# A change to a kernel

A Trainium2 kernel in Tile. Each change is traced through the code before it is run; then its result is given, and at the end why.

## The inputs

From the reference program:

~~~python
kernel_name = 'mk_conv_attn_hybrid_d2_conv_nchw256_b1f00c'
~~~

The reference program's inputs, by name, type and shape:

~~~text
x: float32 [4, 256, 64, 64]
L0_conv_w_in: float32 [256, 256]
L0_conv_w_out: float32 [256, 256]
L0_conv_w_gate: float32 [256, 256]
L0_conv_b_gate: float32 [256]
L0_conv_ln_g: float32 [256]
L0_conv_ln_b: float32 [256]
L0_conv_m_in_w: float32 [1024, 256]
L0_conv_m_conv_w: float32 [512, 4]
L0_conv_m_conv_b: float32 [512]
L0_conv_m_xproj_w: float32 [48, 512]
L0_conv_m_dt_w: float32 [512, 16]
L0_conv_m_dt_b: float32 [512]
L0_conv_m_Alog: float32 [512, 16]
L0_conv_m_D: float32 [512]
L0_conv_m_out_w: float32 [256, 512]
L1_attn_W_in: float32 [1160, 256]
L1_attn_conv_w: float32 [640, 4]
L1_attn_conv_b: float32 [640]
L1_attn_dt_bias: float32 [8]
L1_attn_A_log: float32 [8]
L1_attn_Dp: float32 [8]
L1_attn_gnorm_w: float32 [512]
L1_attn_norm_w: float32 [256]
L1_attn_W_out: float32 [256, 512]
L1_ffn_gate_w: float32 [256, 8]
L1_ffn_gate_b: float32 [8]
L1_ffn_w1: float32 [8, 256, 1024]
L1_ffn_b1: float32 [8, 1024]
L1_ffn_w2: float32 [8, 1024, 256]
L1_ffn_b2: float32 [8, 256]
~~~

## The kernel

This version passes the check below. Parts that the changes do not touch are left out, as marked.

~~~python
from bisect import insort
from contextlib import ExitStack
from heapq import heappop, heappush
import numpy as np
import concourse.bass as bass
import concourse.tile as tile
from concourse import mybir
from concourse.masks import make_identity
from concourse._compat import with_exitstack
F32 = mybir.dt.float32
U32 = mybir.dt.uint32
AF = mybir.ActivationFunctionType
ALU = mybir.AluOpType
AX = mybir.AxisListType
PSUM = bass.MemoryType.PSUM
DRAM = bass.MemoryType.DRAM
P = 128
T = 256
Q = 128
NS = T // Q
C = 256
DI = 512
KC = C // P
KD = DI // P
NST = 16
SQ = 4
R = P // SQ
NG = DI // R
DTR = 16
NH = 8
HD = 64
N2 = 64
TAPS = 4
DTK = 32
NE = 8
FF = 1024
KF = FF // P
FRONT0 = -25
MID0 = -16
TAIL, SSD, BACK = 18, 29, 37
AHEAD = 4
SHIFT = {}
TOK = 4
ROW = TOK + C
class Part:
    def __init__(self, root, steps, like, box):
        self.root, self.steps, self.like, self.box = root, steps, like, box
    @property
    def shape(self):
        return self.like.shape
    def _then(self, step, like, box=None):
        return Part(self.root, self.steps + (step,), like, box or self.box)
    def __getitem__(self, key):
        keys = key if isinstance(key, tuple) else (key,)
        box = None
        if not self.steps:
            box, dim = [], 0
            for k in keys:
                if k is None:
                    continue
                n = self.like.shape[dim]
                dim += 1
                lo, hi, step = k.indices(n) if isinstance(k, slice) else (k, k + 1, 1)
                box.append((lo, hi))
            box = tuple(box)
        return self._then(lambda t: t[key], self.like[key], box)
    def to_broadcast(self, shape):
        return self._then(lambda t: t.to_broadcast(shape), np.broadcast_to(self.like, shape))
    def partition_broadcast(self, n):
        return self._then(lambda t: t.partition_broadcast(n), np.broadcast_to(self.like[None], (n, *self.like.shape)))
    def rearrange(self, how, **sizes):
        return self._then(lambda t: t.rearrange(how, **sizes), self.like)
    def flat(self):
        names = " ".join("abcd"[: len(self.shape) - 1])
        like = np.broadcast_to(self.like.flat[0], (self.shape[0], self.like.size // self.shape[0]))
        return self._then(lambda t: t.rearrange(f"p {names} -> p ({names})"), like)
    def place(self):
        t = self.root.place()
        for step in self.steps:
            t = step(t)
        return t
    def meets(self, box):
        return all(a[0] < b[1] and b[0] < a[1] for a, b in zip(self.box or (), box or ()))
class Root:
    def __init__(self, ring, depth, make, psum):
        self.ring, self.depth, self.make, self.psum = ring, depth, make, psum
        self.tile = self.first = None
        self.seen = []
        self.left = 0
        self.until = 0.0
        self.begun = ring is None
        self.lasting = False
    def place(self):
        if self.tile is None:
            self.tile = self.make()
        return self.tile
class Op:
    def __init__(self, seq, engine, slot, step):
        self.seq, self.engine, self.slot, self.step = seq, engine, slot, step
        self.calls, self.weight, self.lag = [], 0.0, 0.0
        self.port = self.scan = self.ride = self.any_set = False
        self.set = None
        self.behind = self.issued = None
        self.deps, self.users, self.roots = set(), [], []
        self.start = self.end = None
def placed(v):
    return v.place() if isinstance(v, Part) else v
class Plan:
    SIGNAL = {"DVE": 0.13, "ACT": 0.19, "PE": 0.21, "POOL": 0.12}
    BEHIND = {"DVE": .17, "ACT": 0.14, "PE": 0.0, "POOL": 0.13}
    LANES = 8
    SPARE = {}
    PATIENCE = 4.0
    def __init__(self, tc):
        self.tc, self.nc = tc, tc.nc
        self.ops = []
        self.slot(0)
        self.open = None
        self.scans = []
    def tile(self, make, shape, ring, depth, psum=False):
        return Part(Root(ring, depth, make, psum), (), np.broadcast_to(np.float32(0), shape), None)
    def fixed(self, ap):
        p = Part(Root(None, 0, None, False), (), np.broadcast_to(np.float32(0), ap.shape), None)
        p.root.tile = ap
        return p
    def slot(self, n, step=0):
        self.now, self.step = n + step, step
    def note(self, engine, weight, f, args, kw, outs, ins, join=None, lag=0.0, port=False, ride=False):
        op = self.ops[-1] if join is not None and self.open == (join, self.now) else None
        if op is None:
            op = Op(len(self.ops), engine, self.now, self.step)
            self.ops.append(op)
        self.open = (join, self.now) if join is not None else None
        op.calls.append((f, args, kw))
        op.weight += weight
        op.lag = max(op.lag, lag)
        op.port, op.ride = op.port or port, op.ride or ride
        for parts, writes in ((ins, False), (outs, True)):
            for p in parts:
                if not isinstance(p, Part):
                    continue
                root = p.root
                if root not in op.roots:
                    op.roots.append(root)
                    root.left += 1
                    root.first = root.first or op
                for other, wrote, box in root.seen:
                    if other is not op and (writes or wrote) and p.meets(box):
                        op.deps.add(other)
                if writes and p.box is None:
                    root.seen.clear()
                if not root.lasting:
                    root.seen.append((op, writes, p.box))
        return op
    @staticmethod
    def width(p):
        n = 1
        for d in p.shape[1:]:
            n *= d
        return n
    @staticmethod
    def on_sbuf(p):
        return not (isinstance(p, Part) and p.root.psum) and not isinstance(p, (int, float)) and p is not None
    def mm(self, out, left, right, **kw):
        rows, n = out.shape[0], self.width(right)
        w = max(0.224, n / 592) if rows > 64 else max(0.12, n / 1100) if rows > 32 else max(0.15, n / 1500)
        self.note("PE", w, self.nc.tensor.matmul, (out, left, right), kw, (out,), (left, right), join=out.root)
    def transpose(self, out, src, ident):
        w = 0.11 if src.shape[0] > 64 else 0.2
        self.note("PE", w, self.nc.tensor.transpose, (out, src, ident), {}, (out,), (src,), join=out.root)
    def act(self, out, src, func, **kw):
        aps = sum(isinstance(v, Part) or hasattr(v, "ap") for v in kw.values())
        w = 0.06 + self.width(out) / 1130 + 0.09 * aps
        op = self.note("ACT", w, self.nc.scalar.activation, (out, src, func), kw, (out,), (src, *kw.values()))
        op.any_set = func in (AF.Identity, AF.Copy)
    def copy(self, out, src):
        op = self.note("ACT", 0.05 + self.width(out) / 1200, self.nc.scalar.copy, (out, src), {}, (out,), (src,))
        op.any_set = True
    def acts(self, calls):
        ops = []
        for n, f, args, out, src in calls:
            op = self.note("ACT", n, f, args, {}, (out,) if out is not None else (), (src,))
            op.set = ops
            if ops:
                ops[0].deps |= op.deps
                op.deps = {ops[-1]}
            ops.append(op)
        ops[0].deps -= set(ops)
    def dve(self, name, *args, **kw):
        out, *rest = (*args, *kw.values())
        tensors = [a for a in rest if isinstance(a, Part) or hasattr(a, "ap")]
        n = max(self.width(a) for a in (out, *tensors))
        port = len([a for a in tensors if self.on_sbuf(a) and self.width(a) > 1]) > 1
        if name == "tensor_tensor_scan":
            n, port = 2 * n, False
        op = self.note("DVE", (0.06 if n > 4 else 0.1) + n / 960, getattr(self.nc.vector, name), args, kw, (out,), rest, port=port)
        op.scan = name == "tensor_tensor_scan"
        if op.scan:
            self.scans.append(op)
    def tt(self, out, a, b, op):
        self.dve("tensor_tensor", out, a, b, op)
    def gps(self, name, *args, ride=False, **kw):
        w = 0.15 + self.width(args[0]) * 2.1e-3
        f = getattr(self.nc.gpsimd, name)
        self.note("POOL", w, f, args, kw, (args[0],), args[1:], port=True, ride=ride)
    def dma(self, engine, out, src, lag=None, also=None):
        f = (self.nc.scalar if engine == "ACT" else self.nc.sync).dma_start
        if lag is None:
            lag = 3.5 + out.shape[0] * self.width(out) * 4e-6 / 0.37
        return self.note(engine, 0.47, f, (out, src), {}, (out, also), (src,), lag=lag)
    def scatter(self, out, rows, src, bound):
        def f(out, rows, src):
            return self.nc.gpsimd.indirect_dma_start(
                out=out,
                out_offset=bass.IndirectOffsetOnAxis(ap=rows, axis=0),
                in_=src,
                in_offset=None,
                bounds_check=bound,
                oob_is_err=False,
            )
        self.note("POOL", 1.4, f, (out, rows, src), {}, (out,), (rows, src), lag=4.0)
    def order(self):
        engines = ("PE", "DVE", "ACT", "POOL", "SP")
        for op in self.ops:
            op.missing = len(op.deps)
            for d in op.deps:
                d.users.append(op)
            op.ready = 0.0
        waiting = {e: [] for e in engines}
        could = {e: [] for e in engines}
        free = dict.fromkeys(engines, 0.0)
        port = {"DVE": 0.0, "POOL": 0.0}
        rings, queues, events = {}, {}, [0.0]
        for op in sorted(self.ops, key=lambda o: (o.slot, o.seq), reverse=True):
            for root in op.roots:
                if not root.begun and op is root.first:
                    queues.setdefault(root.ring, []).append(root)
        for op in self.ops:
            if not op.missing:
                heappush(waiting[op.engine], (0.0, op.seq, op))
        lanes, landings = ("SP",), []
        done = 0
        scan = before = last = shared = None
        in_set = None
        def room(op, now):
            for root in op.roots:
                if not root.begun:
                    ring, queue = rings.setdefault(root.ring, []), queues[root.ring]
                    ring[:] = [o for o in ring if o.left or o.until > now]
                    while queue[-1].begun:
                        queue.pop()
                    if len(ring) + (queue[-1] is not root) * self.SPARE.get(root.ring, root.depth) >= root.depth:
                        return False
            return True
        while done < len(self.ops):
            if not events:
                left = [o for o in self.ops if o.start is None and not o.missing][:20]
                raise RuntimeError("no order: " + str([(o.engine, o.slot, [r.ring for r in o.roots]) for o in left]))
            now = heappop(events)
            while events and events[0] <= now:
                heappop(events)
            for e in engines:
                while waiting[e] and waiting[e][0][0] <= now:
                    _, _, op = heappop(waiting[e])
                    insort(could[e], (op.slot, op.seq, op))
                if free[e] > now or e in lanes and len(landings) >= self.LANES and landings[-self.LANES] > now:
                    continue
                for i, (_, _, op) in enumerate(could[e]):
                    if e == "ACT" and in_set and not (op.any_set or op.set is in_set):
                        continue
                    if op.ride and not (scan and now - scan.start < 0.2) and now - op.ready < self.PATIENCE:
                        continue
                    if op.port and port["DVE" if e == "POOL" else "POOL"] > now:
                        continue
                    if room(op, now):
                        break
                else:
                    continue
                del could[e][i]
                for root in op.roots:
                    if not root.begun:
                        root.begun = True
                        rings[root.ring].append(root)
                if op.set:
                    in_set = op.set if op is not op.set[-1] else None
                op.start, op.end = now, now + op.weight + op.lag
                free[e] = now + op.weight
                heappush(events, free[e])
                if e in lanes:
                    landings.append(op.end)
                    heappush(events, op.end)
                if op.port:
                    port[e] = free[e]
                if e == "DVE":
                    scan = op if op.scan else None
                    before, last = last, op
                    if op.port:
                        shared = op
                elif op.ride:
                    op.behind = before if scan and now - scan.start < 0.2 else shared
                for root in op.roots:
                    root.left -= 1
                    root.until = max(root.until, op.end + (0.06 if op.lag else self.SIGNAL[e]))
                    if not root.left:
                        heappush(events, root.until)
                for u in op.users:
                    u.missing -= 1
                    late = op.end + (0.06 if op.lag else (self.BEHIND if u.engine == e else self.SIGNAL)[e])
                    u.ready = max(u.ready, late)
                    if u.ride and not u.missing:
                        heappush(events, u.ready + self.PATIENCE)
                    if not u.missing:
                        heappush(waiting[u.engine], (u.ready, u.seq, u))
                        heappush(events, u.ready)
                done += 1
        return sorted(self.ops, key=lambda o: (o.start, o.seq))
    def issue(self):
        for op in self.order():
            for f, args, kw in op.calls:
                op.issued = f(*map(placed, args), **{k: placed(v) for k, v in kw.items()})
            if op.behind is not None:
                self.tc.add_manual_dep(
                    op.issued.ins,
                    op.behind.issued.ins.name,
                    mybir.DependencyInfo(mybir.DependencyClass.Sync, mybir.DependencyReason.DATA),
                    reason="behind what would share the port",
                )
@with_exitstack
def tile_conv_attn_hybrid(ctx: ExitStack, tc: tile.TileContext, a: dict, out: bass.AP, cap: int, st: int):
    nc = tc.nc
    mm = nc.tensor.matmul
    act = nc.scalar.activation
    tt = nc.vector.tensor_tensor
    ts = nc.vector.tensor_scalar
    x = a["x"]
    NB, _, L = x.shape
    NCH = L // T
    NT = NB * L
    NSLOT = NE * cap
    names = iter(range(10**9))
    def nm(s):
        return f"{s}_{next(names)}"
    const = ctx.enter_context(tc.tile_pool(name="const", bufs=1))
    dram1 = ctx.enter_context(tc.tile_pool(name="dram1", bufs=1, space=DRAM))
    tok_d = dram1.tile([NT, C], F32, name="tok_d")
    buf_d = dram1.tile([NSLOT + P, ROW], F32, name="buf_d")
    ident = const.tile([P, P], F32, name="ident")
    make_identity(nc, ident)
    nj = st // P
    units = NT // P + NE - 1
    n_big = (units - NE) // 2
    sizes = (nj, n_big), (1, units - nj * n_big)
    tables = [
        (const.tile([P, n, k], U32, name=f"row_at{k}"), const.tile([P, n], U32, name=f"w_at{k}")) for k, n in sizes
    ]
    def column(value):
        t = const.tile([P, 1], F32, name=nm("col"), tag=nm("col"))
        nc.vector.memset(t, value)
        return t
    one_c = column(1.0)
    eps5_c = column(1e-5)
    EPS = 1.1920928955078125e-07
    epsb_c = column(EPS * 1e-5)
    def mixers(es):
        wp = es.enter_context(tc.tile_pool(name="weights", bufs=1))
        dram2 = es.enter_context(tc.tile_pool(name="dram2", bufs=3, space=DRAM))
        wk = es.enter_context(tc.tile_pool(name="work", bufs=1))
        pw = es.enter_context(tc.tile_pool(name="pw", bufs=1, space=PSUM))
        pu = es.enter_context(tc.tile_pool(name="pu", bufs=1, space=PSUM))
        py_p = es.enter_context(tc.tile_pool(name="py", bufs=1, space=PSUM))
        def load(name, eng=nc.sync):
            src = a[name]
            t = wp.tile(list(src.shape), F32, name=f"w_{name}", tag=f"w_{name}")
            eng.dma_start(t, src)
            return t
        def bank_a():
            return pw.tile([P, 512], F32, name=nm("bank_a"), tag="a", bufs=2)
        w_in = load("w_in")
        w_gate = load("w_gate")
        m_in = load("m_in_w")
        ln_b = load("ln_b")
        m_cw = load("m_conv_w")
# ... lines 383 to 392 left out
        def filled(value, shape, name):
            t = wp.tile(shape, F32, name=name, tag=name)
            nc.gpsimd.memset(t, value)
            return t
        mean_c = filled(1.0 / C, [P, P], "mean_c")
        ones = filled(1.0, [P, P], "ones")
        def mask(name, base, cm, step):
            t = wp.tile([P, P], F32, name=name, tag=name)
            nc.gpsimd.affine_select(
                out=t, in_=ones, pattern=[[step, P]], compare_op=ALU.is_ge, fill=0.0, base=base, channel_multiplier=cm
            )
            return t
        upto = mask("upto", 0, -1, 1)
        after = mask("after", -1, 1, -1)
        def diagonal(scales, name):
            rows, n = scales.shape
            t = wp.tile([rows, n, rows], F32, name=name, tag=name)
            for i in range(n):
                nc.gpsimd.tensor_scalar(t[:, i], ident[:rows, :rows], scales[:, i : i + 1], None, ALU.mult)
            return t
        sum4 = wp.tile([P, R], F32, name="sum4", tag="sum4")
# ... lines 414 to 418 left out
        w_nat = wk.tile([P, KC, C], F32, name="w_nat", tag="sq", bufs=1)
        for m in range(KC):
            for k in range(KC):
                nc.tensor.transpose(
                    pt_s[:, (m * KC + k) * P : (m * KC + k + 1) * P], w_in[:, k, m * P : (m + 1) * P], ident
                )
        nc.scalar.copy(w_nat, pt_s.rearrange("p (m l) -> p m l", m=KC))
        pt_s = bank_a()
        for k in range(KC):
            for m in range(KC):
# ... lines 429 to 434 left out
                )
        nc.scalar.copy(w_gate, pt_s.rearrange("p (k g) -> p k g", k=KC))
        w_cen = wp.tile([P, KC, C], F32, name="w_cen", tag="w_cen")
        w_mean = wp.tile([P, KC], F32, name="w_mean", tag="w_mean")
# ... lines 439 to 448 left out
        m_inb = wp.tile([P, 2 * KD], F32, name="m_inb", tag="m_inb")
        pt_s = bank_a()
        for o in range(2 * KD):
            for k in range(KC):
                mm(pt_s[:, o : o + 1], m_in[:, k, o * P : (o + 1) * P], ln_b[:, k : k + 1], start=k == 0, stop=k == KC - 1)
        nc.scalar.copy(m_inb, pt_s[:, : 2 * KD])
        for k in range(KC):
            ts(m_in[:, k], m_in[:, k], ln_g[:, k : k + 1], None, ALU.mult)
        act(neg_a0, neg_a0, AF.Exp)
        ts(neg_a0, neg_a0, -1.0, None, ALU.mult)
        py = py_p.tile([P, 512], F32, name="py0", tag="py", bufs=1)
        mm(py, ident, m_in[:, 0, :512], start=True, stop=True)
        rank = wp.tile([P, NE], F32, name="rank", tag="rank")
        nc.gpsimd.iota(rank, pattern=[[-1, NE]], base=NE, channel_multiplier=0, allow_small_or_imprecise_dtypes=True)
        base_slot = wp.tile([P, NE], F32, name="base_slot", tag="base_slot")
# ... lines 464 to 466 left out
        n_slots = wp.tile([P, NS], F32, name="n_slots", tag="n_slots")
        nc.gpsimd.memset(n_slots, float(NSLOT))
        number = wp.tile([P, NS], F32, name="number", tag="number")
# ... lines 470 to 472 left out
        SETS = "natural_log_exp_and_others"
        nc.scalar.preload_act_table_set(SETS)
        r = Plan(tc)
        def work(shape, tag, bufs=1):
            return r.tile(lambda: wk.tile(shape, F32, name=nm(tag), tag=tag, bufs=bufs), shape, tag, bufs)
        def bank(pool, tag, bufs):
            def get(*shape):
                make = lambda: pool.tile([P, *shape], F32, name=nm(tag), tag=tag, bufs=bufs)
                return r.tile(make, [P, *shape], tag, bufs, psum=True)
            return get
        bank_a, bank_b, bank_c = bank(pw, "a", 2), bank(pw, "b", 1), bank(pw, "c", 2)
        bank_u = bank(pu, "ub", 1)
        bank_y = bank(py_p, "py", 1)
        def scratch(shape, tag):
            return r.tile(lambda: dram2.tile(shape, F32, name=nm(tag), tag=tag), shape, tag, 3)
        def later(n, name, shape=None):
            r.slot(n)
            src = a[name]
            t = r.fixed(wp.tile(list(shape or src.shape), F32, name=f"w_{name}", tag=f"w_{name}"))
            r.dma("SP", t if shape is None else t[:, :, : src.shape[-1]], src)
            return t
        def later_diagonal(n, scales, name):
            k = scales.shape[1]
            t = r.fixed(wp.tile([P, k, P], F32, name=name, tag=name))
            for i in range(k):
                r.slot(n + 0.2 * i)
                r.gps("tensor_scalar", t[:, i], ident, scales[:, i : i + 1], None, ALU.mult)
            return t
        s_in = later(-22, "W_in", [P, KC, 2 * DI + 2 * N2 + NH + NE])
        s_nw = later(-22, "norm_w")
        s_out = later(-18, "W_out", [P, KD, C + NE])
        s_gn = later(-18, "gnorm_w")
        g_w = later(-18, "gate_w")
        s_cw = later(-17, "conv_w")
        s_cwbc = later(-17, "conv_w_bc")
        s_d = later(-17, "Dp")
        s_cb, s_cbbc, s_dtb, neg_a1, g_b = (
            later(-16, n) for n in ("conv_b", "conv_b_bc", "dt_bias", "A_log", "gate_b")
        )
        taps_x = r.fixed(wp.tile([P, NG, R], F32, name="taps_x", tag="taps_x"))
# ... lines 513 to 527 left out
        for k in range(KC):
            r.tt(g_w[:, k], g_w[:, k], pt_s, ALU.subtract)
        r.copy(s_in[:, :, -NE:], g_w)
        for k in range(KD):
            pt_s = bank_c(KC, P)
            for m in range(KC):
                r.transpose(pt_s[:, m], s_out[:, k, m * P : (m + 1) * P], ident)
            turned = work([P, KC, P], "sq")
            r.copy(turned, pt_s)
            pt_s = bank_c(NE)
            for m in range(KC):
                r.mm(pt_s, turned[:, m], g_w[:, m], start=m == 0, stop=m == KC - 1)
            r.copy(s_out[:, k, C:], pt_s)
        for t in (s_in, s_out, s_cb, s_cbbc, s_dtb, neg_a1, g_b, taps_x, diag_bc, diag_d1):
            t.root.lasting = True
        routed = r.fixed(buf_d)
        def load_x(k_, tag):
            xin = work([P, KC, T], tag)
            r.dma("SP", xin, x[k_.b].rearrange("(k p) l -> p k l", p=P)[:, :, k_.c * T : (k_.c + 1) * T])
            return xin
        def half_tanh(t):
            return nc.scalar.activation(t, t, AF.Tanh, scale=0.5)
        def silus(*tiles, gates=0):
            def weight(t):
                return 0.06 + Plan.width(t) / 1130
            load = 1.3
            calls = [(weight(t), nc.scalar.activation, (t, t, AF.Silu), t, t) for t in tiles]
            calls += [(weight(t[:, :KC]), half_tanh, (t[:, :KC],), t[:, :KC], t[:, :KC]) for t in tiles[:gates]]
            calls[0] = (calls[0][0] + load, *calls[0][1:])
            calls.append((load, nc.scalar.preload_act_table_set, (SETS,), None, None))
            r.acts(calls)
        def inv_sqrt(dst, src, eps, scale=1.0):
            r.act(dst, src, AF.Ln, bias=eps, scale=scale)
            r.act(dst, dst, AF.Exp, scale=-0.5)
        def over_channels(t):
            return t[:, None, :].to_broadcast([P, KC, T])
        def halo(raw, tag, first):
            if first:
                r.gps("memset", raw[:, :, : TAPS - 1], 0.0)
            else:
                r.gps("tensor_copy", raw[:, :, : TAPS - 1], carry[tag])
        def keep(raw, tag):
            tail = work([raw.shape[0], raw.shape[1], TAPS - 1], f"tail_{tag}", 2)
            r.gps("tensor_copy", tail, raw[:, :, T:])
            carry[tag] = tail
        def spread_rows(d):
            return d.rearrange("(j g) c l -> (g c) j l", j=KD)
        def to_taps(raw, tag):
            d = scratch([NG, R, TAPS - 1 + T], tag)
            r.dma("SP", spread_rows(d), raw)
            return d
        def tapped(d, j):
            t = work([P, SQ, T], "raw4", 2)
            for k in range(TAPS):
                r.dma(
                    "SP",
                    t[k * R : (k + 1) * R],
                    d[j * SQ : (j + 1) * SQ, :, k : k + T].rearrange("g c l -> c g l"),
                )
            return t
        def convolve_taps(raw4, weights, j, dst, bias, get):
            pi = get(T)
            for i in range(SQ):
                r.mm(pi[i * R : (i + 1) * R], weights[:, j * SQ + i], raw4[:, i], start=True, stop=True)
            r.act(dst, pi, AF.Identity, bias=bias[:, j : j + 1])
        def convolve(raw, weights, j, dst, bias, get):
            pi = get(T)
            for k in range(TAPS):
                r.mm(pi, weights[:, j * TAPS + k], raw[:, j, k : k + T], start=k == 0, stop=k == TAPS - 1)
            r.act(dst, pi, AF.Identity, bias=bias[:, j : j + 1])
        carry = {}
        class Chunk:
            def __init__(self, i, b, c):
                self.i, self.b, self.c, self.nth = i, b, c, -1
            def at(self, n):
                self.nth += 1
                r.slot(self.i * NST, n + SHIFT.get(self.nth, 0.0))
        def front0(k_):
            first = k_.c == 0
# ... lines 607 to 697 left out
        for i in range(3):
            t = wp.tile([P, SQ, T], F32, name=f"da{i}", tag=f"da{i}")
            nc.gpsimd.memset(t[:, :, 0:1], 0.0)
            da_bufs.append(t)
        turn = iter(range(10**9))
        def decay_tile():
            return r.tile(lambda: da_bufs[next(turn) % len(da_bufs)], [P, SQ, T], "da", len(da_bufs))
        def scan(k_):
            later = k_.c > 0
            k_.hlast = work([P, NG, SQ], "hlast", 2)
            bc4 = []
            for f in range(SQ):
                k_.at(f - AHEAD)
                t = work([P, 2, T], "bc4", SQ + 2)
                for q in range(SQ):
                    r.dma("SP", t[q * R : (q + 1) * R], k_.bc_d[:, f * SQ + q].partition_broadcast(R))
                bc4.append(t)
                if later:
                    if f == 0:
                        b0 = work([P, SQ], "b0", 2)
                    r.copy(b0[:, f : f + 1], t[:, 0, :1])
            for j in range(KD):
                both = []
                for name, src in (("dt4", k_.dt_d), ("u4", k_.u_d)):
                    k_.at(j * SQ - AHEAD)
                    t = work([P, SQ, T], name, 2)
                    for q in range(SQ):
                        r.dma(
                            "SP", t[q * R : (q + 1) * R], src[j * SQ : (j + 1) * SQ].rearrange("g c l -> c g l")
                        )
                    both.append(t)
                dt4, u4 = both
                if j % 2 == 0:
                    both = []
                    for s, name, n in ((1, "pass", -AHEAD), (0, "gate", 3)):
                        k_.at(j * SQ + n)
                        t = work([P, 2, T], name)
                        r.dma("SP", t, k_.gx_d[s * KD + j : s * KD + j + 2].rearrange("j p l -> p j l"))
                        both.append(t)
                    passed, gate = both
                sl = slice(j * SQ, (j + 1) * SQ)
                k_.at(j * SQ - 1)
                if later:
                    e0 = work([P, SQ, SQ], "e0", 2)
                    r.gps("tensor_tensor", e0, neg_a0[:, sl], dt4[:, :, 0:1].to_broadcast([P, SQ, SQ]), ALU.mult)
                    r.act(e0, e0, AF.Exp)
                    r.gps("tensor_tensor", e0, e0, k_.prev.hlast[:, sl], ALU.mult)
                    u0 = work([P, SQ, SQ], "u0", 2)
                    r.gps(
                        "tensor_tensor",
                        u0,
                        b0[:, None].to_broadcast([P, SQ, SQ]),
                        u4[:, :, 0:1].to_broadcast([P, SQ, SQ]),
                        ALU.mult,
                    )
                    r.gps("tensor_tensor", e0, e0, u0, ALU.add)
                for f in range(SQ):
                    u = j * SQ + f
                    bc = bc4[f]
                    k_.at(u - 1)
                    da = decay_tile()
                    for q in range(SQ):
                        r.act(da[:, q, 1:], dt4[:, q, 1:], AF.Exp, scale=neg_a0[:, j * SQ + q, f : f + 1])
                    k_.at(u)
                    ub = bank_u(SQ, T)
                    t0 = 0
                    if later:
                        t0 = 1
                        r.copy(ub[:, :, 0], e0[:, :, f])
                    r.tt(ub[:, :, t0:], u4[:, :, t0:], bc[:, 0, None, t0:].to_broadcast([P, SQ, T - t0]), ALU.mult)
                    h = work([P, SQ, T], "h", 3)
                    r.dve("tensor_tensor_scan", h.flat(), da.flat(), ub.flat(), 0.0, ALU.mult, ALU.add)
                    k_.at(u + 1)
                    r.copy(k_.hlast[:, sl, f], h[:, :, T - 1])
                    p = work([P, SQ, T], "p", 2)
                    r.gps("tensor_tensor", p, h, bc[:, 1, None, :].to_broadcast([P, SQ, T]), ALU.mult, ride=True)
                    k_.at(u + 2)
                    if f == 0:
                        if j % 2 == 0:
                            py = bank_y(2, T)
                            for i in range(2):
                                r.act(py[:, i], passed[:, i], AF.Copy, scale=m_d[:, j + i : j + i + 1])
                    for i in range(SQ):
                        r.mm(
                            py[i * R : (i + 1) * R, j % 2],
                            sum4,
                            p[:, i],
                            start=False,
                            stop=j % 2 == 1 and f == SQ - 1 and i == SQ - 1,
                            skip_group_check=True,
                        )
                    r.open = None
                if j == 0:
                    k_.g = work([P, KD, T], "g0")
                if j % 2 == 1:
                    r.tt(k_.g[:, j - 1 : j + 1], gate, py, ALU.mult)
        def tail0(k_):
            k_.at(TAIL - AHEAD)
            xin = load_x(k_, "xtail")
            z = work([P, KC, T], "z")
            r.dma("SP", z, k_.z_d.rearrange("k p l -> p k l"))
            k_.at(TAIL)
            po = bank_b(KC, T)
            for m in range(KC):
                for k in range(KD):
                    r.mm(po[:, m], m_out[:, k, m * P : (m + 1) * P], k_.g[:, k], start=k == 0, stop=k == KD - 1)
            r.dve("scalar_tensor_tensor", z, z, 1.0, po, ALU.add, ALU.mult)
            k_.at(TAIL + 1)
            k_.x1 = x1 = bank_b(NS, C)
            for s in range(NS):
                toks = slice(s * Q, (s + 1) * Q)
                for k in range(KC):
                    r.mm(x1[:, s], xin[:, k, toks], w_res[:, k], start=k == 0, stop=False)
                for k in range(KC):
                    r.mm(x1[:, s], z[:, k, toks], w_out[:, k], start=False, stop=k == KC - 1)
        def front1(k_):
            first = k_.c == 0
            x1 = k_.x1
            stats = work([P, NS, nc.vector.BN_STATS_DIM], "stats", 2)
            mv = work([P, NS, nc.vector.BN_AGGR_DIM], "mv", 2)
            for s in range(NS):
                r.dve("bn_stats", out=stats[:, s], in_=x1[:, s])
                r.dve("bn_aggr", out=mv[:, s], in_=stats[:, s])
            k_.at(TAIL + 2)
            logs = work([P, 2, NS], "logs", 2)
            scale = work([P, 2, NS], "scale", 2)
            shift = work([P, 2, NS], "shift", 2)
            ratio = work([P, NS], "ratio", 2)
            r.act(logs[:, 0], mv[:, :, 1], AF.Ln, bias=epsb_c, scale=1.0 + EPS)
            r.act(logs[:, 1], mv[:, :, 1], AF.Ln, bias=eps5_c)
            r.act(scale, logs, AF.Exp, scale=-0.5)
            r.dve(
                "scalar_tensor_tensor",
                shift,
                mv[:, None, :, 0].to_broadcast([P, 2, NS]),
                -1.0,
                scale,
# ... lines 835 to 850 left out
            xn = work([P, KC, T], "xn")
            r.copy(xn, pt)
            r.tt(ratio, ratio, scale[:, 1], ALU.mult)
            raw = work([P, KD, TAPS - 1 + T], "raw")
# ... lines 855 to 858 left out
            for mp in range(2):
                pi = bank_b(2, T)
                for m in range(2):
                    o = DI + (mp * 2 + m) * P
                    for k in range(KC):
                        r.mm(pi[:, m], s_in[:, k, o : o + P], xn[:, k], start=k == 0, stop=k == KC - 1)
                r.copy(raw[:, mp * 2 : mp * 2 + 2, TAPS - 1 :], pi)
            keep(raw, "raw1")
            d = to_taps(raw, "raw1_d")
# ... lines 868 to 870 left out
            for k in range(KC):
                r.mm(pi, s_in[:, k, o : o + P], xn[:, k], start=k == 0, stop=k == KC - 1)
            r.copy(rbc[:, 0, TAPS - 1 :], pi)
            keep(rbc, "rbc")
            o = 2 * DI + 2 * N2
# ... lines 876 to 881 left out
            v = work([P, NS, NH], "dv", 2)
            r.tt(v, pd[:, :, :NH], s_dtb[:, None].to_broadcast([P, NS, NH]), ALU.add)
            r.tt(res[:, :, C:], pd[:, :, NH:], ratio[:, :, None].to_broadcast([P, NS, NE]), ALU.mult)
            k_.pre1 = pre1 = work([P, 2 * KD, T], "pre1")
            for mp in range(2):
                k_.at(TAIL + 6 + mp)
                pi = bank_b(2, T)
                for m in range(2):
                    o = (mp * 2 + m) * P
                    for k in range(KC):
                        r.mm(pi[:, m], s_in[:, k, o : o + P], xn[:, k], start=k == 0, stop=k == KC - 1)
                r.copy(pre1[:, mp * 2 : mp * 2 + 2], pi)
            k_.at(TAIL + 6)
            e = work([P, NS, NH], "de", 2)
# ... lines 896 to 910 left out
            k_.da1 = da = work([P, NS, NH], "da1", 2)
            r.tt(da, dt, neg_a1[:, None].to_broadcast([P, NS, NH]), ALU.mult)
            for j in range(KD):
                k_.at(TAIL + 6 + j)
# ... lines 915 to 919 left out
        def ssd(k_):
# ... lines 921 to 938 left out
            for s in range(NS):
# ... lines 940 to 961 left out
                r.tt(gm, pg, upto, ALU.mult)
                r.tt(decay, decay, gm[:, None].to_broadcast([P, NH, Q]), ALU.mult)
                r.tt(cdec, cdec, cc[:, None, sl].to_broadcast([P, hh, Q]), ALU.mult)
                px = bank_c(NH, HD)
                for j in range(KD):
                    r.transpose(px[:, 2 * j : 2 * j + 2].flat(), xs[:, j, sl], ident)
                xdt = work([P, NH, HD], "xdt")
                r.tt(xdt, px, dt[:, s, :, None].to_broadcast([P, NH, HD]), ALU.mult)
                pb = bank_c(N2)
                r.transpose(pb, bcs[:N2, sl], ident[:N2, :N2])
                bt = work([P, N2], "bt", 2)
                r.copy(bt, pb)
                k_.at(SSD + 3 + 3 * s)
                state = carry["state"]
                po = bank_c(KD, Q)
                def half(h):
                    return po[h % 2 * HD : (h % 2 + 1) * HD, h // 2]
# ... lines 979 to 982 left out
                for h in range(NH):
                    hs, q = halves[h % 2], h // 2
                    r.mm(half(h), state[hs, q], cdec[hs, q], start=False, stop=h == NH - 1, skip_group_check=True)
                r.tt(xdt, xdt, dend[:, :, None].to_broadcast([P, NH, HD]), ALU.mult)
                r.tt(sz[:, :, sl], sz[:, :, sl], po, ALU.mult)
                ph = bank_c(hh, HD)
                for g, hs in enumerate(halves):
                    r.mm(ph[hs], bt, xdt[:, g::2], start=True, stop=True)
                new = work([P, hh, HD], "state", 2)
                r.tt(new, state, hend[:, :, None].to_broadcast([P, hh, HD]), ALU.mult)
                r.tt(new, new, ph, ALU.add)
                carry["state"] = new
# ... lines 995 to 997 left out
        def back1(k_):
# ... lines 999 to 1029 left out
            def small(tag):
                return work([P, NS, NE], tag, 2)
            def per(t):
                return t[:, :, None].to_broadcast([P, NS, NE])
            def along(t):
                return t[:, None].to_broadcast([P, NS, NE])
            ex = small("ex")
            r.tt(ex, pl, rstd.to_broadcast([P, NS, NE]), ALU.mult)
            r.tt(ex, ex, along(g_b), ALU.add)
            red = work([P, 5, NS], "red", 2)
# ... lines 1040 to 1069 left out
            dest = r.tile(
                lambda: wk.tile([P, NS], U32, name=nm("dest"), tag="dest", bufs=2), [P, NS], "dest", 2
# ... lines 1072 to 1084 left out
        for i in range(NSLOT // P // 5):
            r.slot(i)
            dst = buf_d[i * P * 5 : (i + 1) * P * 5, :].rearrange("(p k) w -> p k w", p=P)
            clear.append(r.dma("SP", dst, blank[:, :1, :ROW].to_broadcast([P, 5, ROW]), also=routed))
        clear.append(r.dma("SP", buf_d[NSLOT:], blank[:, 0, :ROW], also=routed))
        lag = 2
        for i in range(len(chunks) + lag):
# ... lines 1092 to 1096 left out
            if one:
                one.at(MID0)
                todo.append(one.pre0)
            if two:
                two.at(SSD - 1)
# ... lines 1102 to 1122 left out
        def line(i, *shape):
            n = int(np.prod(shape))
            part = room[i][:, used[i] : used[i] + n]
            used[i] += n
            return part.rearrange("p (a b) -> p a b", b=shape[1]) if len(shape) > 1 else part
        def iota(t, step, n, cm=0):
            r.gps("iota", t, [[step, n]], 0, cm, allow_small_or_imprecise_dtypes=True)
            return t
        def over(t, n, inner):
            return t[:, :, None].to_broadcast([P, *n]) if inner else t[:, None].to_broadcast([P, *n])
        per = cap // P
        which_e, place = iota(line(0, NE), 1, NE), iota(line(0, nj), P, nj, 1)
        counts, one, zero_e, n_units, pairs, ends, starts, taken, rest, gone = (line(0, NE) for _ in range(10))
        r.gps("memset", one, 1.0)
        r.gps("memset", zero_e, 0.0)
        r.copy(counts, total)
        for sums, first, step, n in ((n_units, 0, P, per), (pairs, P, 2 * P, per // 2)):
            steps, some = line(0, n), line(0, NE, n)
# ... lines 1141 to 1143 left out
        def upto_here(ends, starts, n):
            r.dve("tensor_tensor_scan", ends, one, n, 0.0, ALU.mult, ALU.add)
            r.tt(starts, ends, n, ALU.subtract)
        upto_here(ends, starts, pairs)
        r.dve("tensor_scalar", taken, starts, -1.0, float(n_big), ALU.mult, ALU.add)
        r.dve("scalar_tensor_tensor", taken, taken, 0.0, pairs, ALU.max, ALU.min)
        r.dve("scalar_tensor_tensor", rest, taken, -2.0, n_units, ALU.mult, ALU.add)
        r.dve("tensor_scalar", gone, taken, float(st), None, ALU.mult)
        for (k, nblk), (rows_at, ws_at), n_blocks, behind in zip(sizes, tables, (taken, rest), (zero_e, gone)):
            rows_at, ws_at = r.fixed(rows_at), r.fixed(ws_at)
            upto_here(ends, starts, n_blocks)
# ... lines 1155 to 1175 left out
            r.dve("tensor_scalar", which, which, float(NE - 1), float(P), ALU.min, ALU.mult)
            r.tt(ws_at, which, place[:, :1].to_broadcast([P, nblk]), ALU.add)
        r.issue()
    def experts(es):
        wp = es.enter_context(tc.tile_pool(name="expert_w", bufs=3))
        wk = es.enter_context(tc.tile_pool(name="expert_work", bufs=2))
        pt_p = es.enter_context(tc.tile_pool(name="pt", bufs=2, space=PSUM))
        ph_p = es.enter_context(tc.tile_pool(name="ph", bufs=4, space=PSUM))
        po_p = es.enter_context(tc.tile_pool(name="po", bufs=2, space=PSUM))
        zero = wk.tile([P, C], F32, name="zero", tag="zero", bufs=1)
        nc.vector.memset(zero, 0.0)
        def gather(out, src, rows, n):
            nc.gpsimd.indirect_dma_start(
                out=out,
                out_offset=None,
                in_=src,
                in_offset=bass.IndirectOffsetOnAxis(ap=rows, axis=0),
                bounds_check=n - 1,
                oob_is_err=False,
            )
        W1, W2 = KC * FF, KF * C
        def begin(nj, i):
            w = wp.tile([P, W1 + W2 + KF + C], F32, name=nm("w"), tag="w")
            row_at, w_at = tables[nj == 1]
            st = nj * P
            rows = wk.tile([P, 2, ROW], F32, name=nm("rows"), tag="rows", bufs=4)[:, :nj]
# ... lines 1202 to 1204 left out
            tn = wk.tile([P, 2, C], F32, name=nm("tn"), tag="tn")
            for j in range(nj):
                act(tn[:, j], rows[:, j, TOK:], AF.Identity, scale=rows[:, j, 1:2], bias=rows[:, j, 2:3])
            number = wk.tile([P, 2], U32, name=nm("number"), tag="number", bufs=4)[:, :nj]
            nc.vector.tensor_copy(number, rows[:, :, 3])
            xt = wk.tile([P, KC, 2 * P], F32, name=nm("xt"), tag="xt")[:, :, :st]
            pt = pt_p.tile([P, KC, 2 * P], F32, name=nm("pt"), tag="pt")[:, :, :st]
# ... lines 1212 to 1218 left out
        for at, (_, nj, _) in enumerate(line_up):
# ... lines 1220 to 1225 left out
            hid = wk.tile([P, KF, 2 * P], F32, name=nm("hid"), tag="hid")[:, :, :st]
            for f in range(KF):
                if f == KF // 2 and at + 1 < len(line_up):
                    now = begin(*line_up[at + 1][1:])
                ph = ph_p.tile([P, 2 * P], F32, name=nm("ph"), tag="ph")[:, :st]
# ... lines 1231 to 1236 left out
            y = wk.tile([P, 2, C], F32, name=nm("y"), tag="y")[:, :nj]
            fixed = wk.tile([P, 2, C], F32, name=nm("fixed"), tag="fixed")[:, :nj]
            ok = wk.tile([P, 2, C], U32, name=nm("ok"), tag="ok", bufs=1)[:, :nj]
            po = po_p.tile([P, 2, C], F32, name=nm("po"), tag="po")[:, :nj]
            for j in range(nj):
                for f in range(KF):
                    mm(po[:, j], hid[:, f, j * P : (j + 1) * P], w2[:, f], start=f == 0, stop=f == KF - 1)
            tt(y, po, b2[:, None].to_broadcast([P, nj, C]), ALU.add)
            for j in range(nj):
                act(y[:, j], y[:, j], AF.Copy, scale=rows[:, j, 0:1])
# ... lines 1247 to 1249 left out
            tt(ok, y, y, ALU.not_equal)
            nc.vector.copy_predicated(fixed, ok, zero[:, None].to_broadcast([P, nj, C]))
            tt(fixed, fixed, rows[:, :, TOK:], ALU.add)
            for j in range(nj):
# ... lines 1254 to 1261 left out
    def turn(es):
        wk = es.enter_context(tc.tile_pool(name="out_work", bufs=4))
        pt_p = es.enter_context(tc.tile_pool(name="out_ps", bufs=6, space=PSUM))
        W = 1024
        nj = W // P
        half = nj // 2
        for b in range(NB):
            for c in range(L // W):
                i = b * L + c * W
                rows = wk.tile([P, nj, C], F32, name=nm("outrows"), tag="outrows")
                nc.sync.dma_start(rows, tok_d[i : i + W].rearrange("(p j) d -> p j d", p=P))
                o = wk.tile([P, KC, W], F32, name=nm("o"), tag="o")
                for k in range(KC):
                    for h in range(2):
                        pt = pt_p.tile([P, half, P], F32, name=nm("pto"), tag="pto")
# ... lines 1277 to 1281 left out
                        else:
                            nc.scalar.copy(to, pt)
                nc.scalar.dma_start(out[b].rearrange("(k p) l -> p k l", p=P)[:, :, c * W : (c + 1) * W], o)
    for phase in (mixers, experts, turn):
        with ExitStack() as es:
            if phase is mixers:
                es.enter_context(tc.manual_schedule())
            phase(es)
def layouts(i):
    def blocks(w):
        w = np.asarray(w)
        return w.reshape(-1, P, w.shape[1]).transpose(1, 0, 2)
    def cols(v):
        return np.asarray(v).reshape(-1, P).T
    def wide(w):
        pad = np.zeros((w.shape[0], DTK - DTR), w.dtype)
        return np.concatenate([w[:, :DTR], pad, w[:, DTR:]], axis=1)
    def by_tap(w):
        return np.asarray(w).reshape(KD, P, TAPS).transpose(1, 0, 2).reshape(P, KD * TAPS)
    def by_row(w):
        return np.asarray(w).reshape(NG, R, TAPS).transpose(2, 1, 0).reshape(P, NG)
    def spread(v):
        return np.broadcast_to(np.asarray(v), (P, len(v)))
# ... lines 1305 to 1349 left out
def kernel(**inputs):
# ... lines 1351 to 1358 left out
    for name, v in given.items():
        arrays[f"in_{name}_dram"] = v
        args[name] = nc.dram_tensor(
            f"in_{name}_dram", v.shape, mybir.dt.from_np(v.dtype), kind="ExternalInput"
        ).ap()
    out = nc.dram_tensor("out_dram", (nb, C, hh * ww), F32, kind="ExternalOutput").ap()
# ... lines 1365 to 1369 left out
~~~

## The check

Each version is built for the chip and then run in the instruction-level simulator with its race detector on. The run must end, and the outputs must be finite and agree with the reference within bounds. A version can fail by a data race, a semaphore race, a deadlock, NaN or inf, wrong values, a read of memory that it has not written, or a refusal by the build. The simulator fills memory that was never written with NaN and refuses most reads of bytes that still belong to an earlier tile. Tile gives a tile its slot at its first write; tiles of one tag take their slots in the order in which the code first writes them, while other ready work may be reordered; a deadlock over slots is found when the kernel is built.

## Change 1, to the kernel above

~~~diff
--- before.py
+++ after.py
@@ -763,7 +763,7 @@
                     t0 = 0
                     if later:
                         t0 = 1
-                        r.copy(ub[:, :, 0], e0[:, :, f])
+                        r.dve("tensor_copy", ub[:, :, 0], e0[:, :, f])
                     r.tt(ub[:, :, t0:], u4[:, :, t0:], bc[:, 0, None, t0:].to_broadcast([P, SQ, T - t0]), ALU.mult)
                     h = work([P, SQ, T], "h", 3)
                     r.dve("tensor_tensor_scan", h.flat(), da.flat(), ub.flat(), 0.0, ALU.mult, ALU.add)
~~~

### Trace

1. One hunk, in `scan`, under `if later:`. `r.copy(ub[:, :, 0], e0[:, :, f])` (ScalarE `nc.scalar.copy`) becomes `r.dve("tensor_copy", ub[:, :, 0], e0[:, :, f])` (VectorE). It writes column 0 of PSUM tile `ub` (pool `pu`, tag "ub", bufs 1, shape [128, 4, 256] fp32) and reads SBUF tile `e0` (pool `wk`, tag "e0", bufs 2, shape [128, 4, 4]). There is no new tile and no hand-written semaphore.

2. Does `dve` hand the operands over correctly? `out, *rest = (*args, *kw.values())` gives `out = ub[:, :, 0]` and `rest = [e0[:, :, f]]`. `note` receives `(out,)` as writes and `rest` as reads, which are the sets `copy` passed as `(out,), (src,)`. The call issued is `nc.vector.tensor_copy(dest, src)`, destination first. Both views have shape [128, 4], so `n = 4` and the weight is `0.1 + 4/960`, about 0.104, against 0.053 before. `port` needs more than one SBUF tensor and only `e0` is one, so it is False. The operands arrive in the right roles.

3. Is the write legal for VectorE? The Trainium skill, "PSUM — Partial Sum Buffer", lets VectorE write PSUM in 4-byte dtypes and warns that narrower elements replace whole words; `ub` is F32. The four elements sit at byte offsets 0, 1024, 2048 and 3072, all multiples of 4, across two banks. The next line, `r.tt(ub[:, :, t0:], ...)`, is a VectorE write over both banks at offsets 4, 1028, 2052, 3076 onward. The source for f = 0 reads bytes 0, 16, 32, 48 of a 64-byte row, and for f = 3 bytes 12, 28, 44, 60. The copy has one SBUF input and no PSUM input. Every access is aligned and in bounds.

4. Who writes `e0` before the read, and what orders them? The chain is GpSimd mult, `r.act(e0, e0, AF.Exp)`, GpSimd mult by `hlast`, then `r.gps("tensor_tensor", e0, e0, u0, ALU.add)`. That last write has `box` None, so `root.seen.clear()` leaves that op's write as the entry, and `meets` on an empty box is True. All four copies (f = 0..3) therefore get the add in `deps`, and `order` starts them after it. In issue order the write precedes the read on one Tile tile, and Tile places the GpSimd-to-VectorE semaphore. The `e0` slot (j = 0 and 2 share the two buffers with j = 1 and 3) is released after all accessors, now including the VectorE copies.

5. Is all of `ub` written before the scan? On the first chunk of a batch, `later` is False, `t0 = 0` and the changed line does not run. On a later chunk, for u = 0, a middle u = 7 (j = 1, f = 3) and the last u = 15 (j = 3, f = 3), the copy writes box (0,128),(0,4),(0,1) and `tt` writes (0,128),(0,4),(1,256). These are disjoint, so neither depends on the other. `ub.flat()` has `box` None and meets both, which puts the scan after both in the plan. Tile tracks the read-after-write of copy and scan on one engine and emits the wait; the Trainium skill, "VectorE: DVE Perf Modes", warns that the drain alone would not make that read safe. All 1024 columns are written.

6. Is there a new bank conflict? After the change the copy, the `tt` and the scan are the only accessors of `ub`, and all are VectorE. The ScalarE write beside a VectorE write on the same banks is gone. `bank_u` is the only printed user of `pu`, so one cross-engine pair is removed and none is added.

7. Can the single "ub" slot deadlock? Root u needs `room`: `len(ring) + (queue[-1] is not root) * depth >= depth` blocks it until root u−1 has `left` 0 and `until` has passed, and until it heads the queue. The scan of u−1 is thus issued before either writer of u, on the same in-order VectorE queue. If `tt` of u starts first and begins the root, the queue skips it through `while queue[-1].begun`, and the copy follows once `e0` is ready. VectorE ops are issued in start order, so each waits only on work issued earlier. `e0` needs `k_.prev.hlast`, whose copies follow scans of the previous chunk, which come earlier in the "ub" queue. No cycle forms.

8. What changes among the neighbours? In `order`, a VectorE op sets `scan = op if op.scan else None` and shifts `before, last`. A riding `p` op may now get the copy as `behind`, or fall to `shared`. Both started before it, so `op.behind.issued` exists when `add_manual_dep` runs, and the edge points backward. On ScalarE, `r.copy(k_.hlast[:, sl, f], ...)` and the `da` activations keep their own `deps`. The `da` buffers are persistent tiles handed out by `next(turn) % 3` at first placement; `room` holds at most three live roots. Whether the next buffer in turn is the free one depends on order: da(u) ends with scan u, and scans run in "ub" order, so the oldest is freed first. The copy sits between no stateful VectorE pair, since each scan starts from `0.0`.

9. The values are unchanged: an fp32 copy, with `da[:, :, 0:1]` at 0.0 so the scan takes `ub[:, :, 0]` as its first state. The timing shift reorders front0, mid0, ssd and back1, which are partly left out.

10. No fault follows from the printed lines. The riskiest new access is the VectorE read of `e0[:, :, f]` written by GpSimd, closed by the dependency on `r.gps("tensor_tensor", e0, e0, u0, ALU.add)`. The remaining risk is the reshuffled plan in code left out. The version should pass.

Verdict before the run: it passes the check (chance of passing: 91 in 100).

### Result

The version passed the check. It also gave the right result on a Trainium2 chip.

## Why change 1 passed

A near version failed with a data race:

~~~text
PsumBankConflict: PSUM bank conflict (core 0): Activation WRITE(ub_213_1143) and the earlier DVE WRITE(ub_213_1143) both use PSUM bank 5, partitions 0-31, and nothing orders them: the earlier instruction is DVE instruction #77 and engine Activation is only synchronized with DVE instructions through #75.
Prior Instruction I-1148 : DVE TensorTensor wait:S[DVE_49]>=75 out=[dt.float32@ub_213_1143_set+1:[[1024, 128], [256, 4], [1, 255]]] in=[dt.float32@u4_166_930_set+1:[[1024, 128], [256, 4], [1, 255]], dt.float32@bc4_123_740_set+1:[[512, 128], [0, 4], [1, 255]]] op=AluOpType.mult  update:S[DVE_49]++1
[cut]
~~~

From that version to this one:

~~~diff
--- before.py
+++ after.py
@@ -118,5 +118,4 @@
         self.open = None
         self.scans = []
-        self.apart = []
     def tile(self, make, shape, ring, depth, psum=False):
         return Part(Root(ring, depth, make, psum), (), np.broadcast_to(np.float32(0), shape), None)
@@ -178,5 +177,4 @@
         op = self.note("ACT", 0.05 + self.width(out) / 1200, self.nc.scalar.copy, (out, src), {}, (out,), (src,))
         op.any_set = True
-        return op
     def acts(self, calls):
         ops = []
@@ -200,7 +198,6 @@
         if op.scan:
             self.scans.append(op)
-        return op
     def tt(self, out, a, b, op):
-        return self.dve("tensor_tensor", out, a, b, op)
+        self.dve("tensor_tensor", out, a, b, op)
     def gps(self, name, *args, ride=False, **kw):
         w = 0.15 + self.width(args[0]) * 2.1e-3
@@ -319,14 +316,7 @@
         return sorted(self.ops, key=lambda o: (o.start, o.seq))
     def issue(self):
-        apart = {}
-        for pair in self.apart:
-            for a, b in (pair, pair[::-1]):
-                apart[a] = b
         for op in self.order():
             for f, args, kw in op.calls:
                 op.issued = f(*map(placed, args), **{k: placed(v) for k, v in kw.items()})
-            other = apart.get(op)
-            if other is not None and other.issued is not None:
-                self.tc.declare_no_dep(op.issued.ins, other.issued.ins, reason="no element in common")
             if op.behind is not None:
                 self.tc.add_manual_dep(
@@ -774,8 +764,6 @@
                     if later:
                         t0 = 1
-                        head = r.copy(ub[:, :, 0], e0[:, :, f])
-                    rest = r.tt(ub[:, :, t0:], u4[:, :, t0:], bc[:, 0, None, t0:].to_broadcast([P, SQ, T - t0]), ALU.mult)
-                    if later:
-                        r.apart.append((head, rest))
+                        r.dve("tensor_copy", ub[:, :, 0], e0[:, :, f])
+                    r.tt(ub[:, :, t0:], u4[:, :, t0:], bc[:, 0, None, t0:].to_broadcast([P, SQ, T - t0]), ALU.mult)
                     h = work([P, SQ, T], "h", 3)
                     r.dve("tensor_tensor_scan", h.flat(), da.flat(), ub.flat(), 0.0, ALU.mult, ALU.add)
~~~

The risk was the two writers of `ub`. The head write covers `ub[:, :, 0]` and `r.tt` covers `ub[:, :, 1:]`. They share no element but do share both banks: of each bank's 512 fp32 columns, 2 are head columns and 510 belong to `tt`.

The deciding rule is in the Trainium skill, "PSUM — Partial Sum Buffer": two engines on one bank × quadrant collide even at disjoint columns. The message applies the same rule.

The near version kept `head = r.copy(...)` on ScalarE and called `declare_no_dep(..., reason="no element in common")` on that pair. The message's earlier write, I-1148, is the `tt`: offset +1, pattern `[[1024, 128], [256, 4], [1, 255]]`. The Activation write to `ub_213_1143` is the head copy: it names the same tile as the `tt`, and the head copy is the only ScalarE writer of that tile in `scan`. Activation was synchronized through DVE #75 while `tt` is #77, so bank 5 was unguarded.

The plan's boxes are disjoint, so `Plan.note` never ordered this pair. In the kernel before the change the same ScalarE copy was safe because Tile orders two engines on one bank and nothing removed that edge.

Here `r.dve("tensor_copy", ub[:, :, 0], e0[:, :, f])` leaves copy, `tt` and scan all on VectorE. No second engine touches those banks in `mixers`, and no dependency is waived.

The trace in hindsight. The forecast was right. Step 6 decided it: all three accessors of `ub` are VectorE. 

Step 6 did not say what guarded the old ScalarE write, namely Tile's same-bank ordering. Step 10 ranked the `e0` read as riskiest, while the near run points to the banks of `ub`.

Steps 4 and 5 leaned on Tile placing the waits. Step 8's "no stateful VectorE pair" and step 9's reordering rested partly on left-out lines. The check settles the doubt about the reshuffled plan for this build, and the chip run gave the right result.

To carry over. When a change moves one of several writers of a PSUM tile to another engine, or waives a dependency because no element is shared, list the engines per bank × quadrant rather than per element. Any two different engines there must stay ordered.
